# A change to a kernel

A Trainium2 kernel in raw Bass. Each change is traced through the code before it is run; then its result is given, and at the end why.

## The inputs

From the reference program:

~~~python
kernel_name = 'mk_gnn_resnorm_d1_gnn_r32_89f8e5'
_drawn_inputs = setup_inputs
def setup_inputs(seed: int=0):
    np.random.seed(seed)
    _w = jnp.asarray
    def _rec_inputs():
        import jax
        import jax.numpy as jnp
        _gk = jax.random.key(seed)
        x = -0.0002117 + 1 * jax.random.normal(jax.random.fold_in(_gk, 1), (10000, 512), jnp.float32)
        src = jax.random.randint(jax.random.fold_in(_gk, 2), (10000,), 0, 10000, jnp.int32)
        dst = jnp.minimum((10000 * jax.random.uniform(jax.random.fold_in(_gk, 3), (10000,)) ** 2.0).astype(jnp.int32), 9999)
        _o = jnp.argsort(dst, stable=True)
        src = src[_o]
        dst = dst[_o]
        return (x, src, dst)
    x, src, dst = _rec_inputs()
    def _L0_gnn_setup():
        import jax, jax.numpy as jnp
        import numpy as np
        from functools import partial
        N_NODES = 50000
        N_EDGES = 5000
        D = 512
        N_LAYERS = 8
        LN_EPS = 1e-05
        def _layer_norm(x, g, b):
            mu = jnp.mean(x, axis=-1, keepdims=True)
            var = jnp.mean(jnp.square(x - mu), axis=-1, keepdims=True)
            return (x - mu) * jax.lax.rsqrt(var + LN_EPS) * g + b
        key = jax.random.key(seed)
        ks = jax.random.split(key, 4)
        features = jax.random.normal(ks[0], (N_NODES, D), dtype=jnp.float32)
        src = jax.random.randint(ks[1], (N_EDGES,), 0, N_NODES, dtype=jnp.int64)
        dst = jax.random.randint(ks[2], (N_EDGES,), 0, N_NODES, dtype=jnp.int64)
        Ws = jax.random.normal(ks[3], (N_LAYERS, D, D), dtype=jnp.float32) * (1.0 / np.sqrt(D))
        bs = jnp.zeros((N_LAYERS, D), dtype=jnp.float32)
        ln_g = jnp.ones((N_LAYERS, D), dtype=jnp.float32)
        ln_b = jnp.zeros((N_LAYERS, D), dtype=jnp.float32)
        return {'features': features, 'src': src, 'dst': dst, 'Ws': Ws, 'bs': bs, 'ln_g': ln_g, 'ln_b': ln_b}
    _L0_gnn_all = _L0_gnn_setup()
    _L0_gnn_in = {k: v for k, v in _L0_gnn_all.items() if k in ('Ws', 'bs', 'ln_g', 'ln_b')}
    del _L0_gnn_all
    return {'x': x, 'src': src, 'dst': dst, 'L0_gnn_Ws': _L0_gnn_in['Ws'], 'L0_gnn_bs': _L0_gnn_in['bs'], 'L0_gnn_ln_g': _L0_gnn_in['ln_g'], 'L0_gnn_ln_b': _L0_gnn_in['ln_b']}
def setup_inputs(seed=0):
    import zlib
    import numpy as np
    out = dict(_drawn_inputs(seed))
    spreads = {'L0_gnn_bs': (0.0, 0.1), 'L0_gnn_ln_g': (1.0, 0.2), 'L0_gnn_ln_b': (0.0, 0.1)}
    factors = {}
    for name, (base, spread) in spreads.items():
        noise = np.random.default_rng([zlib.crc32(name.encode()), seed]).standard_normal(out[name].shape)
        drawn = base * np.exp(spread * noise) if base else spread * noise
        out[name] = jnp.asarray(drawn.astype(out[name].dtype))
    for name, factor in factors.items():
        out[name] = (out[name] * factor).astype(out[name].dtype)
    return out
~~~

## The kernel

This version passes the check below.

~~~python
import concourse.bass as bass
from concourse import mybir
from contextlib import ExitStack
N = 10000
E = 10000
D = 512
LAYERS = 8
EPS = 1e-5
P = 128
KB = D // P
ET = P - 1
NE = 80
NR = 80
PADDED = NR * P
GS = 5
UN = 2 * GS
FS = 4
COLS = 8
C_LAST, C_MID, C_NIN, C_NINM, C_NOUT, C_ROW = range(6)
PRIME = 8
f32, f32r, i32, bf16 = mybir.dt.float32, mybir.dt.float32r, mybir.dt.int32, mybir.dt.bfloat16
ALU = mybir.AluOpType
ACT = mybir.ActivationFunctionType
def done(n):
    return n + PRIME
def build(nc, x, src, dst, Ws, bs, ln_g, ln_b, out):
    hbuf = nc.dram_tensor("h_rows", (PADDED, D), f32).ap()
    ntab_d = nc.dram_tensor("node_table", (PADDED, COLS), f32).ap()
    ctx = ExitStack()
    with ctx:
        def sb(n, s, d=f32):
            return ctx.enter_context(nc.sbuf_tensor(n, s, d))
        def sem(n):
            return ctx.enter_context(nc.semaphore(n))
        agg_t = sb("agg_t", [P, KB, PADDED])
        w_hi = sb("w_hi", [P, KB, D], f32r)
        w_lo = sb("w_lo", [P, KB, D], f32r)
        w_raw = sb("w_raw", [P, 2, D])
        b_rows = sb("b_rows", [2, D], f32r)
        zcol = sb("zcol", [P, KB])
        b_raw = w_raw
        bet = sb("bet", [P, D])
        s_hi = sb("s_hi", [P, 2, KB, P], f32r)
        s_lo = sb("s_lo", [P, 2, KB, P], f32r)
        b_high = s_hi[0:2, 0, :, :].rearrange("p a b -> p (a b)")
        rows = sb("rows", [P, GS, D])
        gam = rows[:, 4, :]
        sel = sb("sel", [P, 2, P])
        iota = sb("iota", [P, P])
        ones2 = sb("ones2", [2, P], f32r)
        negm = sb("negm", [2, 1])
        idx_now = sb("idx_now", [P, NE + GS], i32)
        idx_h = sb("idx_h", [P, NE + GS], i32)
        idx_f = sb("idx_f", [P, NR], i32)
        wgt_m = sb("wgt_m", [P, NE + 2])
        wgt_l = sb("wgt_l", [P, NE + 2])
        rel_m = sb("rel_m", [P, NE + 2])
        rel_l = sb("rel_l", [P, NE + 2])
        q0_m = sb("q0_m", [1, NE], i32)
        q0_l = sb("q0_l", [1, NE], i32)
        counts = sb("counts", [1, 2], i32)
        slot = sb("slot", [P, UN], i32)
        slot2 = sb("slot2", [P, 2 * FS], i32)
        stats = sb("stats", [P, FS, 6])
        mv = sb("mv", [P, FS, 2])
        var = sb("var", [P, FS])
        rstd = sb("rstd", [P, FS])
        mhalf = sb("mhalf", [P, 1])
        ps_a = [ctx.enter_context(nc.psum_tensor(f"ps_a{i}", [P, KB, P], f32)) for i in range(2)]
        ps_y = [ctx.enter_context(nc.psum_tensor(f"ps_y{i}", [P, D], f32)) for i in range(2)]
        ps_s = [ctx.enter_context(nc.psum_tensor(f"ps_s{i}", [P, D], f32)) for i in range(2)]
        class Space:
            at = 0
        def part(shape, d=f32):
            size = 1
            for v in shape[1:]:
                size *= v
            words = size * (2 if d is bf16 else 4) // 4
            flat = agg_t[:, :, :].rearrange("p k n -> p (k n)")[0:shape[0], Space.at:Space.at + words]
            Space.at += words
            if d is not f32:
                flat = flat.bitcast(d)
            if len(shape) == 3:
                flat = flat.rearrange("p (a b) -> p a b", b=shape[2])
            return flat
        src_i = part([P, NE], i32)
        dst_i = part([P, NE], i32)
        hilo_i = part([P, 4, NE], i32)
        hilo = part([P, 4, NE], bf16)
        iota_b = part([P, P], bf16)
        hot = [part([P, NE, n], bf16) for n in (NR, P, NR, P)]
        zero_bf = part([P, P], bf16)
        zero_row = part([P, D])
        node_i = part([NR, P], i32)
        iota_i = part([P, P], i32)
        valid = part([NR, P])
        outs, ins = part([NR, P]), part([NR, P])
        act_l, act_m = part([NR, P]), part([NR, P])
        row_sums = part([NR, 2])
        scan_l, scan_m = part([NR, P]), part([NR, P])
        before = part([NR, 2])
        totals = part([P, 2])
        ones_np = part([NR, P])
        lower = part([NR, NR])
        ntab = part([NR, P, COLS])
        t1, t2, t3 = part([NR, P]), part([NR, P]), part([NR, P])
        r1, r2 = part([NR, P]), part([NR, P])
        fidx = part([NR, P])
        ident = part([P, P])
        pick = part([P, P])
        dtab = part([P, NE, COLS])
        stab = part([P, NE, COLS])
        dslot = part([P, FS, COLS])
        sslot = part([P, FS, COLS])
        q0b = part([P, 2, NE])
        cnt_f, cnt_i, cnt_i2 = part([1, 2]), part([1, 2], i32), part([1, 2], i32)
        Space.at = 0
        xs = part([P, FS, D])
        hf = part([P, FS, D])
        of = part([P, FS, D])
        hot_ok = sem("one_hots_made")
        hist_ok = sem("histograms_done")
        deg_ok = sem("degrees_clipped")
        pow_ok = sem("norms_made")
        sums_ok = sem("row_sums_made")
        pre_ok = sem("prefix_done")
        fid_ok = sem("final_index_made")
        fidt_ok = sem("final_index_transposed")
        table_ok = sem("node_table_made")
        kept_ok = sem("all_table_rows_kept")
        pick_ok = sem("first_ranks_spread")
        v_step = sem("vector_steps")
        p_step = sem("pool_setup_steps")
        rows_clear = sem("zero_row_made")
        h_clear = sem("h_cleared")
        nt_st = sem("node_table_stored")
        tick = sem("pool_ticks")
        cp_idx = sem("index_copied")
        tg_d = [sem(f"dst_row_in{k}") for k in range(FS)]
        tg_s = [sem(f"src_row_in{k}") for k in range(FS)]
        tg_cp = sem("table_rows_kept")
        setup_ok = sem("setup_done")
        g_in = [sem(f"rows_gathered{k}") for k in range(GS)]
        sel_ok = sem("selection_made")
        ix_ok = sem("gather_indices_ready")
        now_ok = sem("indices_switched")
        agg_ok = sem("tile_summed")
        ev_ok = sem("sums_kept")
        edge_ok = sem("first_column_added")
        raw_in = [sem(f"w_chunk_in{k}") for k in range(2)]
        b_in = sem("bias_in")
        gb_in = sem("gamma_beta_in")
        w_ok = sem("w_chunk_split")
        b_ok = sem("bias_split")
        hi_ok = sem("high_half_made")
        lo_ok = sem("low_half_made")
        y_ok = sem("product_done")
        st_ok = sem("stats_made")
        act_tick = sem("act_ticks")
        dve_tick = sem("dve_ticks")
        mv_ok = sem("mean_var_made")
        var_ok = sem("var_eps_made")
        rs_ok = sem("rstd_made")
        t_ok = sem("centred")
        u_ok = sem("normalised")
        h_ok = sem("gelu_done")
        h_st = [sem(f"h_stored{k}") for k in range(2)]
        pe_tick = sem("pe_ticks")
        sp_tick = sem("sp_ticks")
        wh_ok = sem("w_high_made")
        bh_ok = sem("bias_high_made")
        v_tail = sem("tail_cleared")
        zero_ok = sem("column_cleared")
        xf_in = [sem(f"x_tile_in{k}") for k in range(FS)]
        hf_in = [sem(f"h_tile_in{k}") for k in range(FS)]
        f_sum = sem("residual_added")
        f_st = sem("final_stats")
        f_mv = sem("final_mean_var")
        f_ve = sem("final_var_eps")
        f_rs = sem("final_rstd")
        f_o = sem("final_rows_made")
        o_st = [sem(f"out_stored{k}") for k in range(FS)]
        o_last = sem("out_tail_stored")
        block = ctx.enter_context(nc.Block())
        def tile_counts(eng):
            eng.wait_ge(setup_ok, 1)
            mid = eng.value_load(counts[0:1, 0:1], min_val=2, max_val=NR // 2)
            last = eng.value_load(counts[0:1, 1:2], min_val=2, max_val=NR // 2)
            return mid, last, mid * 2, last * 2
        FULL = N // P
        TAIL = N - FULL * P
        FLOOP = FULL // FS * FS
        @block.sync
        def _(sp):
            sp.dma_start(src_i, src).then_inc(h_st[0], 16)
            sp.dma_start(dst_i, dst).then_inc(h_st[1], 16)
            sp.wait_ge(rows_clear, 1)
            sp.dma_start(hbuf.rearrange("(a p) n -> p a n", p=P),
                         zero_row.unsqueeze(1).to_broadcast([P, NR, D])).then_inc(h_clear, 16)
            sp.wait_ge(table_ok, 1)
            sp.dma_start(ntab_d.rearrange("(a b) c -> a b c", b=P), ntab).then_inc(nt_st, 16)
            sp.wait_ge(h_clear, 16)
            pairs_m, pairs_l, nbm, nbl = tile_counts(sp)
            def layer(L, pairs):
                base = L * nbm
                for q in range(KB):
                    sp.wait_ge(w_ok, done(L * KB + q - 1))
                    sp.sem_inc(sp_tick, 1)
                    if q == 0:
                        sp.wait_ge(b_ok, done(L))
                        sp.sem_inc(sp_tick, 1)
                    sp.dma_start(w_raw[:, q % 2, :], Ws[bass.ds(L, 1), q * P:(q + 1) * P, :]
                                 .rearrange("a p n -> p (a n)")).then_inc(raw_in[q % 2], 16)
                sp.wait_ge(w_ok, done(L * KB + KB))
                sp.sem_inc(sp_tick, 1)
                sp.dma_start(b_raw[0:2, 0, :], bs[bass.ds(L, 1), :].rearrange("a n -> (a n)")
                             .partition_broadcast(2)).then_inc(b_in, 16)
                sp.wait_ge(u_ok, done(base))
                sp.sem_inc(sp_tick, 1)
                sp.wait_ge(agg_ok, done(L * NE + NE))
                sp.sem_inc(sp_tick, 1)
                sp.dma_start(gam, ln_g[bass.ds(L, 1), :].rearrange("a n -> (a n)")
                             .partition_broadcast(P)).then_inc(gb_in, 16)
                sp.dma_start(bet[:, :], ln_b[bass.ds(L, 1), :].rearrange("a n -> (a n)")
                             .partition_broadcast(P)).then_inc(gb_in, 16)
                with sp.Fori(0, pairs) as pair:
                    c = pair * 2
                    for k in range(2):
                        j = base + c
                        sp.wait_ge(h_ok, done(j + k + 1))
                        sp.sem_inc(sp_tick, 1)
                        sp.dma_start(hbuf[bass.ds((c + k) * P, P), :], rows[:, 2 + k, :])\
                          .then_inc(h_st[k], 16)
            with sp.Fori(0, LAYERS - 1) as L:
                layer(L, pairs_m)
            layer(LAYERS - 1, pairs_l)
            sp.wait_ge(lo_ok, done((LAYERS - 1) * nbm + nbl))
            sp.sem_inc(sp_tick, 1)
            def load(t, k, n):
                if not isinstance(t, int):
                    sp.wait_ge(f_o, done(t + k - FS + 1))
                    sp.sem_inc(sp_tick, 1)
                sp.dma_start(xs[0:n, k, :], x[bass.ds((t + k) * P, n), :]).then_inc(xf_in[k], 16)
            def store(t, k, n):
                sp.wait_ge(f_o, done(t + k + 1))
                sp.sem_inc(sp_tick, 1)
                sp.dma_start(out[bass.ds((t + k) * P, n), :], of[0:n, k, :])\
                  .then_inc(o_st[k] if n == P else o_last, 16)
            for k in range(FS):
                load(0, k, P)
            with sp.Fori(0, (FLOOP - FS) // FS) as group:
                t = group * FS
                for k in range(FS):
                    store(t, k, P)
                    load(t + FS, k, P)
            for k in range(FS):
                store(FLOOP - FS, k, P)
                if FLOOP + k < FULL:
                    sp.dma_start(xs[:, k, :], x[(FLOOP + k) * P:(FLOOP + k + 1) * P, :]).then_inc(xf_in[k], 16)
                elif FLOOP + k == FULL:
                    sp.dma_start(xs[0:TAIL, k, :], x[FULL * P:N, :]).then_inc(xf_in[k], 16)
            for k in range(FULL - FLOOP):
                store(FLOOP, k, P)
            store(FLOOP, FULL - FLOOP, TAIL)
            for k in range(FS):
                sp.wait_ge(o_st[k], 16 * (FLOOP // FS + (FLOOP + k < FULL)))
            sp.wait_ge(o_last, 16)
        @block.gpsimd
        def _(pool):
            g = nc.gpsimd
            for s in (rs_ok, var_ok, cp_idx, lo_ok):
                pool.sem_inc(s, PRIME)
            g.memset(zero_row, 0.0).then_inc(rows_clear, 1)
            g.iota(node_i, pattern=[[1, P]], base=0, channel_multiplier=P).then_inc(p_step, 1)
            g.iota(iota_i, pattern=[[1, P]], base=0, channel_multiplier=0).then_inc(p_step, 1)
            g.memset(mhalf[:, :], -0.5).then_inc(p_step, 1)
            g.memset(ones_np, 1.0).then_inc(p_step, 1)
            g.memset(lower, 1.0).then_inc(p_step, 1)
            g.memset(ident, 0.0).then_inc(p_step, 1)
            g.memset(pick, 1.0).then_inc(p_step, 1)
            g.memset(negm[:, :], -1.0).then_inc(p_step, 1)
            pool.wait_ge(p_step, 8)
            g.affine_select(out=lower, in_=lower, compare_op=ALU.is_gt, fill=0.0, base=0,
                            pattern=[[1, NR]], channel_multiplier=-1).then_inc(p_step, 1)
            g.affine_select(out=ident, in_=ident, compare_op=ALU.not_equal, fill=1.0, base=0,
                            pattern=[[-1, P]], channel_multiplier=1).then_inc(p_step, 1)
            g.affine_select(out=pick, in_=pick, compare_op=ALU.is_equal, fill=0.0, base=-(ET - 1),
                            pattern=[[0, P]], channel_multiplier=1).then_inc(p_step, 1)
            g.affine_select(out=negm[:, :], in_=negm[:, :], compare_op=ALU.not_equal, fill=0.0, base=0,
                            pattern=[[0, 1]], channel_multiplier=1).then_inc(p_step, 1)
            pool.wait_ge(nt_st, 16)
            with pool.Fori(0, NE // (2 * FS)) as group:
                i = group * (2 * FS)
                for half in range(2):
                    own = slice(half * FS, half * FS + FS)
                    pool.wait_ge(tg_cp, done(2 * (i + (half - 1) * FS)))
                    pool.sem_inc(tick, 1)
                    g.tensor_copy(slot[:, own], dst_i[:, bass.ds(i + half * FS, FS)]).then_inc(cp_idx, 1)
                    g.tensor_copy(slot2[:, own], src_i[:, bass.ds(i + half * FS, FS)]).then_inc(cp_idx, 1)
                    pool.wait_ge(cp_idx, done(group * 4 + half * 2 + 2))
                    pool.sem_inc(tick, 1)
                    for k in range(FS):
                        n = half * FS + k
                        pool.wait_ge(tg_cp, done(2 * (i + n - FS + 1)))
                        pool.sem_inc(tick, 1)
                        g.indirect_dma_start(out=dslot[:, k, :], out_offset=None, in_=ntab_d[:, :],
                                             in_offset=bass.IndirectOffsetOnAxis(ap=slot[:, n:n + 1], axis=0))\
                         .then_inc(tg_d[k], 16)
                        g.indirect_dma_start(out=sslot[:, k, :], out_offset=None, in_=ntab_d[:, :],
                                             in_offset=bass.IndirectOffsetOnAxis(ap=slot2[:, n:n + 1], axis=0))\
                         .then_inc(tg_s[k], 16)
            pairs_m, pairs_l, nbm, nbl = tile_counts(pool)
            def sum_stage(L, table):
                with pool.Fori(0, NE // UN) as group:
                    i = L * NE + group * UN
                    for k in range(UN):
                        if k % GS == 0:
                            pool.wait_ge(ix_ok, L * (NE // GS + 1) + group * 2 + k // GS + 1)
                            pool.sem_inc(tick, 1)
                        pool.wait_ge(agg_ok, done(i + k - GS + 1))
                        pool.sem_inc(tick, 1)
                        g.indirect_dma_start(out=rows[:, k % GS, :], out_offset=None, in_=table[:, :],
                                             in_offset=bass.IndirectOffsetOnAxis(ap=slot[:, k:k + 1], axis=0))\
                         .then_inc(g_in[k % GS], 16)
            def low(j, c, k):
                pool.wait_ge(hi_ok, done(j + 1))
                pool.sem_inc(tick, 1)
                g.tensor_tensor(s_lo[:, k, :, :], agg_t[:, :, bass.ds(c * P, P)], s_hi[:, k, :, :].bitcast(f32),
                                ALU.subtract).then_inc(lo_ok, 1)
            def inverse(j, k):
                pool.wait_ge(mv_ok, done(j + 1))
                pool.sem_inc(tick, 1)
                g.tensor_scalar(var[:, k:k + 1], mv[:, k, 1:2], EPS, None, ALU.add).then_inc(var_ok, 1)
                pool.wait_ge(var_ok, done(j + 1))
                g.tensor_tensor(rstd[:, k:k + 1], var[:, k:k + 1], mhalf[:, :], ALU.pow).then_inc(rs_ok, 1)
            def w_stage(L, pairs):
                base, nb = L * nbm, pairs * 2
                low(base, 0, 0)
                with pool.Fori(0, pairs - 1) as pair:
                    c = pair * 2
                    for k in range(2):
                        low(base + c + k + 1, c + k + 1, 1 - k)
                        inverse(base + c + k, k)
                low(base + nb - 1, nb - 1, 1)
                inverse(base + nb - 2, 0)
                inverse(base + nb - 1, 1)
            def stored(n):
                for k in range(2):
                    pool.wait_ge(h_st[k], 16 + n * 8)
                    pool.sem_inc(tick, 1)
            sum_stage(0, x)
            w_stage(0, pairs_m)
            with pool.Fori(1, LAYERS - 1) as L:
                stored(L * nbm)
                sum_stage(L, hbuf)
                w_stage(L, pairs_m)
            stored((LAYERS - 1) * nbm)
            sum_stage(LAYERS - 1, hbuf)
            w_stage(LAYERS - 1, pairs_l)
            stored((LAYERS - 1) * nbm + nbl)
            IDX1 = 4 * NE // (2 * FS)
            def gather(t, k, n):
                if not isinstance(t, int) or t > 0:
                    pool.wait_ge(f_sum, done(t + k - FS + 1))
                    pool.sem_inc(tick, 1)
                g.tensor_copy(slot[:, k:k + 1], idx_f[:, bass.ds(t + k, 1)]).then_inc(cp_idx, 1)
                pool.wait_ge(cp_idx, done(IDX1 + t + k + 1))
                pool.sem_inc(tick, 1)
                g.indirect_dma_start(out=hf[0:n, k, :], out_offset=None, in_=hbuf[:, :],
                                     in_offset=bass.IndirectOffsetOnAxis(ap=slot[0:n, k:k + 1], axis=0))\
                 .then_inc(hf_in[k], 16)
            def rstd_of(t, k, n):
                pool.wait_ge(f_mv, done(t + k + 1))
                pool.sem_inc(tick, 1)
                g.tensor_scalar(var[0:n, k:k + 1], mv[0:n, k, 1:2], EPS, None, ALU.add).then_inc(f_ve, 1)
                pool.wait_ge(f_ve, done(t + k + 1))
                g.tensor_tensor(rstd[0:n, k:k + 1], var[0:n, k:k + 1], mhalf[0:n, :], ALU.pow).then_inc(f_rs, 1)
            for s in (f_ve, f_rs):
                pool.sem_inc(s, PRIME)
            for k in range(FS):
                gather(0, k, P)
            with pool.Fori(0, (FLOOP - FS) // FS) as group:
                t = group * FS
                for k in range(FS):
                    gather(t + FS, k, P)
                    rstd_of(t, k, P)
            for k in range(FS):
                if FLOOP + k <= FULL:
                    gather(FLOOP, k, P if FLOOP + k < FULL else TAIL)
                rstd_of(FLOOP - FS, k, P)
            for k in range(FULL - FLOOP):
                rstd_of(FLOOP, k, P)
            rstd_of(FLOOP, FULL - FLOOP, TAIL)
        @block.vector
        def _(dve):
            v = nc.vector
            for s in (tg_cp, w_ok, b_ok, mv_ok, t_ok, u_ok, edge_ok, st_ok, f_sum, f_st, f_mv, f_o):
                dve.sem_inc(s, PRIME)
            steps = [0]
            def link(ins, *also):
                steps[0] += 1
                ins.then_inc(v_step, 1)
                dve.wait_ge(v_step, steps[0])
            link(v.memset(zero_bf, 0.0))
            link(v.memset(ones2[:, :].bitcast(f32), 1.0))
            link(v.memset(ntab, 0.0))
            link(v.memset(q0b, 0.0))
            link(v.memset(zcol[:, :], 0.0))
            dve.wait_ge(h_st[0], 16)
            dve.wait_ge(h_st[1], 16)
            for n, e in enumerate((src_i, dst_i)):
                link(v.tensor_scalar(hilo_i[:, 2 * n, :], e, 7, None, ALU.logical_shift_right))
                link(v.tensor_scalar(hilo_i[:, 2 * n + 1, :], e, P - 1, None, ALU.bitwise_and))
            link(v.tensor_copy(hilo, hilo_i))
            link(v.memset(idx_now[:, NE:], 0.0))
            link(v.memset(idx_h[:, NE:], 0.0))
            link(v.tensor_scalar(idx_now[:, 0:NE], src_i, float(N - 1), None, ALU.min))
            dve.wait_ge(p_step, 12)
            link(v.tensor_copy(iota[:, :], iota_i))
            link(v.tensor_copy(iota_b, iota_i))
            for n, h in enumerate(hot):
                w = h.shape[2]
                v.tensor_tensor(h, iota_b[:, 0:w].unsqueeze(1).to_broadcast([P, NE, w]),
                                hilo[:, n, :].unsqueeze(2).to_broadcast([P, NE, w]), ALU.is_equal)\
                 .then_inc(hot_ok, 1)
            link(v.tensor_scalar(valid, node_i, float(N), None, ALU.is_lt))
            dve.wait_ge(hist_ok, 2)
            link(v.tensor_copy(outs, ps_s[0][0:NR, 0:P]))
            link(v.tensor_copy(ins, ps_s[1][0:NR, 0:P]))
            v.tensor_scalar(t1, outs, 1.0, None, ALU.max).then_inc(deg_ok, 1)
            v.tensor_scalar(t2, ins, 1.0, None, ALU.max).then_inc(deg_ok, 1)
            link(v.scalar_tensor_tensor(act_l, ins, 0.0, valid, ALU.is_gt, ALU.mult))
            link(v.scalar_tensor_tensor(act_m, outs, 0.0, act_l, ALU.is_gt, ALU.mult))
            link(v.tensor_tensor_scan(scan_l, ones_np, act_l, 0.0, ALU.mult, ALU.add))
            link(v.tensor_tensor_scan(scan_m, ones_np, act_m, 0.0, ALU.mult, ALU.add))
            v.tensor_copy(row_sums[:, 0:1], scan_l[:, P - 1:P]).then_inc(sums_ok, 1)
            v.tensor_copy(row_sums[:, 1:2], scan_m[:, P - 1:P]).then_inc(sums_ok, 1)
            dve.wait_ge(pre_ok, 2)
            link(v.tensor_copy(before, ps_s[0][0:NR, 0:2]))
            link(v.tensor_copy(totals, ps_s[1][:, 0:2]))
            c_last, c_mid = ntab[:, :, C_LAST], ntab[:, :, C_MID]
            link(v.scalar_tensor_tensor(c_last, scan_l, before[:, 0:1], act_l, ALU.add, ALU.subtract))
            link(v.scalar_tensor_tensor(c_mid, scan_m, before[:, 1:2], act_m, ALU.add, ALU.subtract))
            link(v.scalar_tensor_tensor(t3, c_mid, totals[0:NR, 1:2], act_l, ALU.subtract, ALU.mult))
            link(v.tensor_scalar(ntab[:, :, C_ROW], t3, totals[0:NR, 1:2], None, ALU.add))
            link(v.scalar_tensor_tensor(t3, c_last, totals[0:NR, 0:1], act_l, ALU.subtract, ALU.mult))
            v.tensor_scalar(fidx, t3, totals[0:NR, 0:1], None, ALU.add).then_inc(fid_ok, 1)
            dve.wait_ge(pow_ok, 2)
            for deg, root in ((t1, r1), (t2, r2)):
                link(v.reciprocal(root, root))
                link(v.tensor_tensor(deg, deg, root, ALU.mult))
                link(v.tensor_tensor(deg, deg, root, ALU.mult))
                link(v.tensor_scalar(deg, deg, -0.5, 1.5, ALU.mult, ALU.add))
            link(v.tensor_tensor(ntab[:, :, C_NOUT], t1, r1, ALU.mult))
            link(v.tensor_tensor(t2, t2, r2, ALU.mult))
            link(v.tensor_tensor(ntab[:, :, C_NIN], t2, valid, ALU.mult))
            link(v.tensor_tensor(ntab[:, :, C_NINM], t2, act_m, ALU.mult))
            v.engine_nop().then_inc(table_ok, 1)
            link(v.tensor_scalar(cnt_f, totals[0:1, :], float(2 * P), None, ALU.add))
            link(v.tensor_copy(cnt_i, cnt_f))
            link(v.tensor_scalar(cnt_i2, cnt_i, 8, None, ALU.logical_shift_right))
            link(v.tensor_scalar(counts[0:1, 0:1], cnt_i2[:, 1:2], 2.0, None, ALU.max))
            link(v.tensor_scalar(counts[0:1, 1:2], cnt_i2[:, 0:1], 2.0, None, ALU.max))
            dve.wait_ge(fidt_ok, 1)
            link(v.tensor_copy(idx_f[:, :], ps_s[0][:, 0:NR]))
            with dve.Fori(0, NE // FS) as group:
                i = group * FS
                for k in range(FS):
                    for got, one, kept in ((tg_d, dslot, dtab), (tg_s, sslot, stab)):
                        dve.wait_ge(got[k], i * 4 + 16)
                        dve.sem_inc(dve_tick, 1)
                        v.tensor_copy(kept[:, bass.ds(i + k, 1), :], one[:, k:k + 1, :]).then_inc(tg_cp, 1)
            dve.wait_ge(tg_cp, done(2 * NE))
            v.engine_nop().then_inc(kept_ok, 1)
            link(v.tensor_tensor(wgt_m[:, 0:NE], dtab[:, :, C_NINM], stab[:, :, C_NOUT], ALU.mult))
            link(v.tensor_tensor(wgt_l[:, 0:NE], dtab[:, :, C_NIN], stab[:, :, C_NOUT], ALU.mult))
            link(v.memset(wgt_m[:, NE:NE + 2], 0.0))
            link(v.memset(wgt_l[:, NE:NE + 2], 0.0))
            link(v.memset(rel_m[:, NE:NE + 2], 0.0))
            link(v.memset(rel_l[:, NE:NE + 2], 0.0))
            link(v.tensor_copy(idx_h[:, 0:NE], stab[:, :, C_ROW]))
            dve.wait_ge(pick_ok, 2)
            for n, (c, rel, q0) in enumerate(((C_MID, rel_m, q0_m), (C_LAST, rel_l, q0_l))):
                link(v.tensor_copy(q0b[:, n, 1:NE], ps_s[n][:, 0:NE - 1]))
                link(v.tensor_tensor(rel[:, 0:NE], dtab[:, :, c], q0b[:, n, :], ALU.subtract))
                link(v.tensor_copy(q0[:, :], q0b[0:1, n, :]))
            v.engine_nop().then_inc(setup_ok, 1)
            pairs_m, pairs_l, nbm, nbl = tile_counts(dve)
            SB = NE + 2
            def select(L, i, k, rel, wgt):
                v.tensor_scalar(sel[:, k % 2, :], iota[:, :], rel[:, bass.ds(i, 1)], wgt[:, bass.ds(i, 1)],
                                ALU.is_equal, ALU.mult).then_inc(sel_ok, 1)
            def indices(t, half):
                v.tensor_copy(slot[:, half * GS:half * GS + GS], idx_now[:, bass.ds(t, GS)]).then_inc(ix_ok, 1)
            def zero_tail(nb):
                v.tensor_copy(agg_t[:, :, bass.ds((nb - 2) * P, 2 * P)],
                              zcol[:, :].unsqueeze(2).to_broadcast([P, KB, 2 * P])).then_inc(v_tail, 1)
            def sum_stage(L, rel, wgt, q0):
                base = L * nbm
                dve.wait_ge(lo_ok, done(base))
                dve.sem_inc(dve_tick, 1)
                v.memset(agg_t[:, :, 0:1], 0.0).then_inc(zero_ok, 1)
                indices(0, 0)
                for k in range(2):
                    select(L, k, k, rel, wgt)
                for q in range(KB):
                    with dve.Fori(q * (NE // UN // KB), (q + 1) * (NE // UN // KB)) as group:
                        t = group * UN
                        i = L * NE + t
                        for k in range(UN):
                            r0 = dve.value_load(q0[0:1, bass.ds(t + k, 1)], min_val=0, max_val=N)
                            dve.wait_ge(ev_ok, done(i + k))
                            dve.wait_ge(edge_ok, done(i + k))
                            dve.sem_inc(dve_tick, 1)
                            dve.wait_ge(agg_ok, done(i + k + 1))
                            col = agg_t[:, :, bass.ds(r0, 1)]
                            v.tensor_tensor(col, ps_a[k % 2][:, :, 0:1], col, ALU.add).then_inc(edge_ok, 1)
                            select(L, t + k + 2, k, rel, wgt)
                            if k % GS == 0:
                                indices(t + k + GS, 1 - k // GS)
                    if q == 0:
                        dve.wait_ge(y_ok, done(base))
                        dve.sem_inc(dve_tick, 1)
                    dve.wait_ge(raw_in[q % 2], (L * 2 + q // 2 + 1) * 16)
                    dve.sem_inc(dve_tick, 1)
                    v.tensor_copy(w_hi[:, q, :], w_raw[:, q % 2, :]).then_inc(wh_ok, 1)
                    dve.wait_ge(wh_ok, L * KB + q + 1)
                    v.tensor_tensor(w_lo[:, q, :], w_raw[:, q % 2, :], w_hi[:, q, :].bitcast(f32), ALU.subtract)\
                     .then_inc(w_ok, 1)
                v.tensor_copy(idx_now[:, :], idx_h[:, :]).then_inc(now_ok, 1)
                dve.wait_ge(b_in, (L + 1) * 16)
                dve.sem_inc(dve_tick, 1)
                v.tensor_copy(b_high, b_raw[0:2, 0, :]).then_inc(bh_ok, 1)
                dve.wait_ge(bh_ok, L + 1)
                v.scalar_tensor_tensor(b_rows[:, :], b_high.bitcast(f32), negm[:, :], b_raw[0:2, 0, :],
                                       ALU.mult, ALU.add).then_inc(b_ok, 1)
            def norm(j, k):
                dve.wait_ge(y_ok, done(j + 1))
                v.bn_stats(stats[:, k, :], ps_y[k][:, :]).then_inc(st_ok, 1)
                dve.wait_ge(st_ok, done(j + 1))
                dve.sem_inc(dve_tick, 1)
                v.bn_aggr(mv[:, k, :], stats[:, k, :]).then_inc(mv_ok, 1)
                dve.wait_ge(h_ok, done(j - 1))
                dve.wait_ge(mv_ok, done(j + 1))
                dve.sem_inc(dve_tick, 1)
                v.scalar_tensor_tensor(rows[:, k, :], ps_y[k][:, :], mv[:, k, 0:1], gam,
                                       ALU.subtract, ALU.mult).then_inc(t_ok, 1)
                dve.wait_ge(t_ok, done(j + 1))
                dve.sem_inc(dve_tick, 1)
                dve.wait_ge(rs_ok, done(j + 1))
                v.scalar_tensor_tensor(rows[:, k, :], rows[:, k, :], rstd[:, k:k + 1], bet[:, :],
                                       ALU.mult, ALU.add).then_inc(u_ok, 1)
            def w_stage(L, pairs):
                base, nb = L * nbm, pairs * 2
                dve.wait_ge(gb_in, (L + 1) * 32)
                dve.sem_inc(dve_tick, 1)
                with dve.Fori(0, pairs) as pair:
                    for k in range(2):
                        norm(base + pair * 2 + k, k)
            zero_tail(nbm)
            with dve.Fori(0, LAYERS - 1) as L:
                sum_stage(L, rel_m, wgt_m, q0_m)
                w_stage(L, pairs_m)
            dve.wait_ge(lo_ok, done((LAYERS - 1) * nbm))
            dve.sem_inc(dve_tick, 1)
            zero_tail(nbl)
            sum_stage(LAYERS - 1, rel_l, wgt_l, q0_l)
            w_stage(LAYERS - 1, pairs_l)
            def add(t, k, n):
                for arrived in (xf_in, hf_in):
                    dve.wait_ge(arrived[k], t * (16 // FS) + 16)
                    dve.sem_inc(dve_tick, 1)
                v.tensor_tensor(xs[0:n, k, :], xs[0:n, k, :], hf[0:n, k, :], ALU.add).then_inc(f_sum, 1)
                dve.wait_ge(f_sum, done(t + k + 1))
                v.bn_stats(stats[0:n, k, :], xs[0:n, k, :]).then_inc(f_st, 1)
                dve.wait_ge(f_st, done(t + k + 1))
                dve.sem_inc(dve_tick, 1)
                v.bn_aggr(mv[0:n, k, :], stats[0:n, k, :]).then_inc(f_mv, 1)
            def result(t, k, n, first=False):
                dve.wait_ge(f_mv, done(t + k + 1))
                dve.sem_inc(dve_tick, 1)
                dve.wait_ge(f_rs, done(t + k + 1))
                dve.sem_inc(dve_tick, 1)
                if not first:
                    dve.wait_ge(o_st[k], t * (16 // FS))
                    dve.sem_inc(dve_tick, 1)
                v.tensor_scalar(of[0:n, k, :], xs[0:n, k, :], mv[0:n, k, 0:1], rstd[0:n, k:k + 1],
                                ALU.subtract, ALU.mult).then_inc(f_o, 1)
            add(0, 0, P)
            for k in range(FS):
                add((k + 1) // FS * FS, (k + 1) % FS, P)
                result(0, k, P, first=True)
            with dve.Fori(1, FLOOP // FS - 1) as group:
                t = group * FS
                for k in range(FS):
                    add(t + (k + 1) // FS * FS, (k + 1) % FS, P)
                    result(t, k, P)
            for n in range(FLOOP - FS, FULL + 1):
                k = n % FS
                if n < FULL:
                    add((n + 1) // FS * FS, (n + 1) % FS, P if n + 1 < FULL else TAIL)
                result(n - k, k, P if n < FULL else TAIL)
        @block.scalar
        def _(act):
            a = nc.scalar
            for s in (ev_ok, hi_ok, h_ok):
                act.sem_inc(s, PRIME)
            act.wait_ge(deg_ok, 2)
            a.activation(r1, t1, ACT.Sqrt).then_inc(pow_ok, 1)
            a.activation(r2, t2, ACT.Sqrt).then_inc(pow_ok, 1)
            act.preload_act_table(ACT.Gelu)
            pairs_m, pairs_l, nbm, nbl = tile_counts(act)
            def hold(s, n):
                act.wait_ge(s, n)
                act.sem_inc(act_tick, 1)
            def sum_stage(L, q0):
                hold(lo_ok, done(L * nbm))
                with act.Fori(0, NE // UN) as group:
                    t = group * UN
                    for k in range(UN):
                        i = L * NE + t
                        r0 = act.value_load(q0[0:1, bass.ds(t + k, 1)], min_val=0, max_val=N)
                        hold(agg_ok, done(i + k + 1))
                        hold(edge_ok, done(i + k + 1))
                        a.activation(agg_t[:, :, bass.ds(r0 + 1, P - 1)], ps_a[k % 2][:, :, 1:P], ACT.Copy)\
                         .then_inc(ev_ok, 1)
            def high(j, c, k):
                hold(y_ok, done(j - 1))
                a.activation(s_hi[:, k, :, :], agg_t[:, :, bass.ds(c * P, P)], ACT.Copy).then_inc(hi_ok, 1)
            def gelu(j, j_pair, k):
                hold(u_ok, done(j + 1))
                hold(h_st[k], j_pair * 8 + 16)
                a.activation(rows[:, 2 + k, :], rows[:, k, :], ACT.Gelu).then_inc(h_ok, 1)
            def w_stage(L, pairs):
                base, nb = L * nbm, pairs * 2
                hold(edge_ok, done(L * NE + NE))
                hold(ev_ok, done(L * NE + NE))
                hold(b_ok, done(L + 1))
                high(base, 0, 0)
                high(base + 1, 1, 1)
                with act.Fori(0, pairs - 1) as pair:
                    c = pair * 2
                    for k in range(2):
                        j = base + c
                        high(j + k + 2, c + k + 2, k)
                        gelu(j + k, j, k)
                for k in range(2):
                    gelu(base + nb - 2 + k, base + nb - 2, k)
            with act.Fori(0, LAYERS - 1) as L:
                sum_stage(L, q0_m)
                w_stage(L, pairs_m)
            sum_stage(LAYERS - 1, q0_l)
            w_stage(LAYERS - 1, pairs_l)
        @block.tensor
        def _(pe):
            mm = nc.tensor.matmul
            for s in (agg_ok, y_ok):
                pe.sem_inc(s, PRIME)
            for n in range(2):
                pe.wait_ge(hot_ok, 2 * n + 2)
                acc = ps_s[n][0:NR, 0:P]
                mm(acc, zero_bf[:, 0:NR], zero_bf, start=True, stop=False)
                with pe.Fori(0, NE // 16) as group:
                    for k in range(16):
                        i = group * 16 + k
                        mm(acc, hot[2 * n][:, bass.ds(i, 1), :].rearrange("p a b -> p (a b)"),
                           hot[2 * n + 1][:, bass.ds(i, 1), :].rearrange("p a b -> p (a b)"),
                           start=False, stop=False)
                mm(acc, zero_bf[:, 0:NR], zero_bf, start=False, stop=True).then_inc(hist_ok, 1)
            pe.wait_ge(sums_ok, 2)
            mm(ps_s[0][0:NR, 0:2], lower, row_sums, start=True, stop=True).then_inc(pre_ok, 1)
            mm(ps_s[1][:, 0:2], ones_np, row_sums, start=True, stop=True).then_inc(pre_ok, 1)
            pe.wait_ge(fid_ok, 1)
            nc.tensor.transpose(ps_s[0][:, 0:NR], fidx, ident[0:NR, 0:NR]).then_inc(fidt_ok, 1)
            pe.wait_ge(kept_ok, 1)
            mm(ps_s[0][:, 0:NE], pick, dtab[:, :, C_MID], start=True, stop=True).then_inc(pick_ok, 1)
            mm(ps_s[1][:, 0:NE], pick, dtab[:, :, C_LAST], start=True, stop=True).then_inc(pick_ok, 1)
            pairs_m, pairs_l, nbm, nbl = tile_counts(pe)
            def sum_stage(L):
                with pe.Fori(0, NE // UN) as group:
                    for k in range(UN):
                        i = L * NE + group * UN
                        pe.wait_ge(g_in[k % GS], (L * (NE // GS) + group * 2 + k // GS + 1) * 16)
                        pe.sem_inc(pe_tick, 1)
                        pe.wait_ge(sel_ok, i + L * 2 + k + 1)
                        pe.sem_inc(pe_tick, 1)
                        pe.wait_ge(ev_ok, done(i + k - 1))
                        pe.wait_ge(edge_ok, done(i + k - 1))
                        pe.sem_inc(pe_tick, 1)
                        for b in range(KB):
                            m = mm(ps_a[k % 2][:, b, :], rows[:, k % GS, b * P:(b + 1) * P], sel[:, k % 2, :],
                                   start=True, stop=True)
                        m.then_inc(agg_ok, 1)
            def w_stage(L, pairs):
                base, nb = L * nbm, pairs * 2
                pe.wait_ge(w_ok, done(L * KB + KB))
                pe.sem_inc(pe_tick, 1)
                pe.wait_ge(b_ok, done(L + 1))
                pe.sem_inc(pe_tick, 1)
                with pe.Fori(0, pairs) as pair:
                    c = pair * 2
                    for k in range(2):
                        j = base + c
                        pe.wait_ge(lo_ok, done(j + k + 1))
                        pe.sem_inc(pe_tick, 1)
                        pe.wait_ge(t_ok, done(j + k - 1))
                        pe.sem_inc(pe_tick, 1)
                        mm(ps_y[k][:, :], ones2[:, :], b_rows[:, :], start=True, stop=False)
                        for b in range(KB):
                            for s, w in ((s_hi, w_hi), (s_hi, w_lo), (s_lo, w_hi)):
                                last = s is s_lo and b == KB - 1
                                m = mm(ps_y[k][:, :], s[:, k, b, :], w[:, b, :], start=False, stop=last)
                        m.then_inc(y_ok, 1)
            with pe.Fori(0, LAYERS - 1) as L:
                sum_stage(L)
                w_stage(L, pairs_m)
            sum_stage(LAYERS - 1)
            w_stage(LAYERS - 1, pairs_l)
def kernel(x, src, dst, L0_gnn_Ws, L0_gnn_bs, L0_gnn_ln_g, L0_gnn_ln_b):
    import numpy as np
    import concourse.bacc as bacc
    from concourse.bass_utils import run_bass_kernel_spmd as run
    def tiles(e):
        flat = np.full(NE * ET, N, e.dtype)
        flat[:E] = e
        laid = np.full((P, NE), N, e.dtype)
        laid[:ET] = flat.reshape(NE, ET).T
        return laid
    arrays = {"in_x": np.ascontiguousarray(x), "in_src": tiles(np.asarray(src)), "in_dst": tiles(np.asarray(dst)),
              "in_Ws": np.ascontiguousarray(L0_gnn_Ws), "in_bs": np.ascontiguousarray(L0_gnn_bs),
              "in_ln_g": np.ascontiguousarray(L0_gnn_ln_g), "in_ln_b": np.ascontiguousarray(L0_gnn_ln_b)}
    nc = bacc.Bacc("TRN2", target_bir_lowering=False, num_devices=1)
    args = [nc.dram_tensor(k, v.shape, mybir.dt.from_np(v.dtype), kind="ExternalInput").ap()
            for k, v in arrays.items()]
    args.append(nc.dram_tensor("out_0", (N, D), f32, kind="ExternalOutput").ap())
    build(nc, *args)
    return run(nc, [arrays], core_ids=[0]).results[0]["out_0"]
~~~

## The check

Each version is built for the chip and then run in the instruction-level simulator with its race detector on. The run must end, and the outputs must be finite and agree with the reference within bounds. A version can fail by a data race, a semaphore race, a deadlock, NaN or inf, wrong values, a read of memory that it has not written, or a refusal by the build. The simulator fills memory that was never written with NaN and refuses most reads of bytes that still belong to an earlier tile.

## Change 1, to the kernel above

~~~diff
--- before.py
+++ after.py
@@ -336,12 +336,12 @@
             def w_stage(L, pairs):
                 base, nb = L * nbm, pairs * 2
                 low(base, 0, 0)
+                low(base + 1, 1, 1)
                 with pool.Fori(0, pairs - 1) as pair:
                     c = pair * 2
                     for k in range(2):
-                        low(base + c + k + 1, c + k + 1, 1 - k)
+                        low(base + c + k + 2, c + k + 2, k)
                         inverse(base + c + k, k)
-                low(base + nb - 1, nb - 1, 1)
                 inverse(base + nb - 2, 0)
                 inverse(base + nb - 1, 1)
             def stored(n):
@@ -359,38 +359,43 @@
             w_stage(LAYERS - 1, pairs_l)
             stored((LAYERS - 1) * nbm + nbl)
             IDX1 = 4 * NE // (2 * FS)
-            def gather(t, k, n):
+            def indices(t, half):
+                g.tensor_copy(slot2[:, half * FS:half * FS + FS], idx_f[:, bass.ds(t, FS)]).then_inc(cp_idx, 1)
+                pool.wait_ge(cp_idx, done(IDX1 + t // FS + 1) if isinstance(t, int) else done(IDX1 + 1) + t // FS)
+                pool.sem_inc(tick, 1)
+            def gather(t, k, n, half):
                 if not isinstance(t, int) or t > 0:
                     pool.wait_ge(f_sum, done(t + k - FS + 1))
                     pool.sem_inc(tick, 1)
-                g.tensor_copy(slot[:, k:k + 1], idx_f[:, bass.ds(t + k, 1)]).then_inc(cp_idx, 1)
-                pool.wait_ge(cp_idx, done(IDX1 + t + k + 1))
-                pool.sem_inc(tick, 1)
                 g.indirect_dma_start(out=hf[0:n, k, :], out_offset=None, in_=hbuf[:, :],
-                                     in_offset=bass.IndirectOffsetOnAxis(ap=slot[0:n, k:k + 1], axis=0))\
+                                     in_offset=bass.IndirectOffsetOnAxis(
+                                         ap=slot2[0:n, half * FS + k:half * FS + k + 1], axis=0))\
                  .then_inc(hf_in[k], 16)
             def rstd_of(t, k, n):
-                pool.wait_ge(f_mv, done(t + k + 1))
-                pool.sem_inc(tick, 1)
-                g.tensor_scalar(var[0:n, k:k + 1], mv[0:n, k, 1:2], EPS, None, ALU.add).then_inc(f_ve, 1)
                 pool.wait_ge(f_ve, done(t + k + 1))
                 g.tensor_tensor(rstd[0:n, k:k + 1], var[0:n, k:k + 1], mhalf[0:n, :], ALU.pow).then_inc(f_rs, 1)
-            for s in (f_ve, f_rs):
-                pool.sem_inc(s, PRIME)
+            pool.sem_inc(f_rs, PRIME)
+            indices(0, 0)
             for k in range(FS):
-                gather(0, k, P)
-            with pool.Fori(0, (FLOOP - FS) // FS) as group:
-                t = group * FS
+                gather(0, k, P, 0)
+            def group_of(t, half):
+                indices(t + FS, half)
                 for k in range(FS):
-                    gather(t + FS, k, P)
+                    gather(t + FS, k, P, half)
                     rstd_of(t, k, P)
+            LATER = FLOOP // FS - 2
+            group_of(0, 1)
+            with pool.Fori(0, LATER // 2) as group:
+                for half in range(2):
+                    group_of((group * 2 + half + 1) * FS, half)
+            group_of(LATER * FS, 0) if LATER % 2 else None
+            indices(FLOOP, 1)
             for k in range(FS):
                 if FLOOP + k <= FULL:
-                    gather(FLOOP, k, P if FLOOP + k < FULL else TAIL)
+                    gather(FLOOP, k, P if FLOOP + k < FULL else TAIL, 1)
                 rstd_of(FLOOP - FS, k, P)
-            for k in range(FULL - FLOOP):
-                rstd_of(FLOOP, k, P)
-            rstd_of(FLOOP, FULL - FLOOP, TAIL)
+            for k in range(FULL - FLOOP + 1):
+                rstd_of(FLOOP, k, P if FLOOP + k < FULL else TAIL)
         @block.vector
         def _(dve):
             v = nc.vector
@@ -503,21 +508,22 @@
                 indices(0, 0)
                 for k in range(2):
                     select(L, k, k, rel, wgt)
-                for q in range(KB):
-                    with dve.Fori(q * (NE // UN // KB), (q + 1) * (NE // UN // KB)) as group:
+                def tiles(first, end):
+                    with dve.Fori(first, end) as group:
                         t = group * UN
                         i = L * NE + t
                         for k in range(UN):
                             r0 = dve.value_load(q0[0:1, bass.ds(t + k, 1)], min_val=0, max_val=N)
-                            dve.wait_ge(ev_ok, done(i + k))
                             dve.wait_ge(edge_ok, done(i + k))
                             dve.sem_inc(dve_tick, 1)
-                            dve.wait_ge(agg_ok, done(i + k + 1))
+                            dve.wait_ge(ev_ok, done(i + k + 1))
                             col = agg_t[:, :, bass.ds(r0, 1)]
                             v.tensor_tensor(col, ps_a[k % 2][:, :, 0:1], col, ALU.add).then_inc(edge_ok, 1)
                             select(L, t + k + 2, k, rel, wgt)
                             if k % GS == 0:
                                 indices(t + k + GS, 1 - k // GS)
+                for q in range(KB):
+                    tiles(q, q + 1)
                     if q == 0:
                         dve.wait_ge(y_ok, done(base))
                         dve.sem_inc(dve_tick, 1)
@@ -527,14 +533,16 @@
                     dve.wait_ge(wh_ok, L * KB + q + 1)
                     v.tensor_tensor(w_lo[:, q, :], w_raw[:, q % 2, :], w_hi[:, q, :].bitcast(f32), ALU.subtract)\
                      .then_inc(w_ok, 1)
-                v.tensor_copy(idx_now[:, :], idx_h[:, :]).then_inc(now_ok, 1)
+                tiles(KB, KB + 1)
                 dve.wait_ge(b_in, (L + 1) * 16)
                 dve.sem_inc(dve_tick, 1)
                 v.tensor_copy(b_high, b_raw[0:2, 0, :]).then_inc(bh_ok, 1)
                 dve.wait_ge(bh_ok, L + 1)
                 v.scalar_tensor_tensor(b_rows[:, :], b_high.bitcast(f32), negm[:, :], b_raw[0:2, 0, :],
                                        ALU.mult, ALU.add).then_inc(b_ok, 1)
-            def norm(j, k):
+                tiles(KB + 1, NE // UN)
+                v.tensor_copy(idx_now[:, :], idx_h[:, :]).then_inc(now_ok, 1)
+            def centre(j, k):
                 dve.wait_ge(y_ok, done(j + 1))
                 v.bn_stats(stats[:, k, :], ps_y[k][:, :]).then_inc(st_ok, 1)
                 dve.wait_ge(st_ok, done(j + 1))
@@ -545,6 +553,7 @@
                 dve.sem_inc(dve_tick, 1)
                 v.scalar_tensor_tensor(rows[:, k, :], ps_y[k][:, :], mv[:, k, 0:1], gam,
                                        ALU.subtract, ALU.mult).then_inc(t_ok, 1)
+            def scale(j, k):
                 dve.wait_ge(t_ok, done(j + 1))
                 dve.sem_inc(dve_tick, 1)
                 dve.wait_ge(rs_ok, done(j + 1))
@@ -554,9 +563,15 @@
                 base, nb = L * nbm, pairs * 2
                 dve.wait_ge(gb_in, (L + 1) * 32)
                 dve.sem_inc(dve_tick, 1)
-                with dve.Fori(0, pairs) as pair:
+                centre(base, 0)
+                with dve.Fori(0, pairs - 1) as pair:
+                    j = base + pair * 2
                     for k in range(2):
-                        norm(base + pair * 2 + k, k)
+                        centre(j + k + 1, 1 - k)
+                        scale(j + k, k)
+                centre(base + nb - 1, 1)
+                scale(base + nb - 2, 0)
+                scale(base + nb - 1, 1)
             zero_tail(nbm)
             with dve.Fori(0, LAYERS - 1) as L:
                 sum_stage(L, rel_m, wgt_m, q0_m)
@@ -621,7 +636,7 @@
                         i = L * NE + t
                         r0 = act.value_load(q0[0:1, bass.ds(t + k, 1)], min_val=0, max_val=N)
                         hold(agg_ok, done(i + k + 1))
-                        hold(edge_ok, done(i + k + 1))
+                        hold(ev_ok, done(i + k))
                         a.activation(agg_t[:, :, bass.ds(r0 + 1, P - 1)], ps_a[k % 2][:, :, 1:P], ACT.Copy)\
                          .then_inc(ev_ok, 1)
             def high(j, c, k):
@@ -651,6 +666,15 @@
                 w_stage(L, pairs_m)
             sum_stage(LAYERS - 1, q0_l)
             w_stage(LAYERS - 1, pairs_l)
+            act.sem_inc(f_ve, PRIME)
+            def add_eps(t, k, n):
+                hold(f_mv, done(t + k + 1))
+                a.activation(var[0:n, k:k + 1], mv[0:n, k, 1:2], ACT.Copy, bias=EPS).then_inc(f_ve, 1)
+            with act.Fori(0, FLOOP // FS) as group:
+                for k in range(FS):
+                    add_eps(group * FS, k, P)
+            for k in range(FULL - FLOOP + 1):
+                add_eps(FLOOP, k, P if FLOOP + k < FULL else TAIL)
         @block.tensor
         def _(pe):
             mm = nc.tensor.matmul
~~~

### Trace

1. The diff, hunk by hunk.
- Pool `w_stage`: `low` runs two tiles ahead; touches `s_lo`, `lo_ok`, `hi_ok`.
- Pool final phase: one copy of four index columns into halves of `slot2`; `cp_idx` counts groups; `EPS` add leaves Pool; `f_ve` prime leaves Pool.
- DVE `sum_stage`: `tiles(first, end)`; first-column add now waits `ev_ok` of its own tile; the `agg_ok` wait goes.
- DVE bias and `idx_now` placement: bias split after group 4, index switch last.
- DVE `norm` split into `centre` and `scale`, interleaved.
- ACT `sum_stage`: waits `ev_ok` of the previous tile instead of `edge_ok` of its own.
- ACT tail: `add_eps` writes `var`, increments `f_ve`.

2. `low` two ahead. Does `low(base+c+k+2, ..., k)` overwrite `s_lo[:, k]` while PE still reads it for tile j = base+c+k? `low` waits `hi_ok` done(j+3), which is `high(j+2)`, and that holds `y_ok, done(j+1)`: the product of tile j is finished. The read of `s_hi` is covered by the same `hi_ok`. Coverage with nb=24: 0, 1, then 2 to 23 from eleven trips. Every tile once, counts in order.

3. Deadlock in the W stage, tiles relative to base. ACT: high 0, 1, then high 2, gelu 0, high 3, gelu 1. Pool: low 0, 1, low 2, inverse 0, low 3, inverse 1. DVE: centre 0, centre 1, scale 0, centre 2, scale 1. PE tile 0 needs lo 1, tile 1 needs lo 2 and `t_ok` base count: both available. high 2 needs y 1, so low 2 runs, then inverse 0 needs `mv_ok` 1 from centre 0. centre 1 needs y 2, scale 0 needs `rs_ok` 1, gelu 0 needs `u_ok` 1, high 3 needs y 2, low 3 follows. centre 2 needs y 3 (lo 3, `t_ok` 1) and `h_ok` 1 from gelu 0, whose scale 0 is already issued. A middle trip has the same shape. At the end centre(nb-1) needs `h_ok` nb-2 from gelu nb-3, whose scale ran in the last trip; inverse nb-2 and nb-1 then need only centres. No cycle.

4. Reuse inside `centre`/`scale`. bn_stats of j+2 overwrites `stats[:, k]`, read by bn_aggr j, whose `mv_ok` was waited in centre j. bn_aggr j+2 overwrites `mv[:, k]`: its DVE reader was waited by `t_ok` in scale j, its Pool reader by `rs_ok` in scale j. `rows[:, k]` is rewritten after `wait_ge(h_ok, done(j - 1))`, so gelu j-2 has read it. `rstd[:, k]` of j+2 is written after `mv_ok` j+3, and that bn_aggr sits behind scale j in DVE's strict FIFO and behind a wait on the bn_stats that followed it. `ps_y[k]` is freed by `t_ok`, after both reads. In-place scale waits `t_ok` of its own tile.

5. The central swap: ACT for tile i writes columns r0+1 to r0+127, then DVE adds column r0. Can ACT of tile i+1 now run beside DVE of tile i on the same column? `q0` of a tile is the rank of edge 126 of the previous tile, and ranks come from an exclusive scan in node order, looked up for sorted destinations, hence never fall. DVE i touches r0; ACT i+1 starts at r0'+1 with r0' ≥ r0. Example r0=40, r0'=95: column 40 against 96 to 222, disjoint; with r0'=40, column 40 against 41 onward, disjoint. DVE i+1 adds at r0', last written by ACT i or DVE i; it waits `ev_ok` i+2 and `edge_ok` i+1. ACT i+1 overwriting ACT i's surplus is ordered by `hold(ev_ok, done(i + k))`. Values agree too: column r0 is never overwritten after receiving sums.

6. PSUM banks there. ACT i and DVE i read `ps_a[k % 2]`; the Trainium skill's page "PSUM — Partial Sum Buffer" says two engines on one bank and quadrant collide, even reading. DVE waits `ev_ok` done(i+k+1), so ACT i has finished. ACT i+1 uses the other tensor, each a full 2 KiB bank. PE refills for tile T after `ev_ok` and `edge_ok` reach T-1, so both readers of T-2 are done. The bank stays exclusive.

7. Removed `agg_ok` wait on DVE. It also guarded `sel[:, k % 2, :]` for tile t+k+2 and `slot`. `ev_ok` i+k+1 follows ACT's `hold(agg_ok, done(i + k + 1))`, so PE has consumed the selection and the gather. At k=0 `indices(t+5, 1)` overwrites slots 5 to 9, used by tiles up to t-1, already summed. Equivalent by transitivity.

8. Layer start: ACT no longer waits for DVE's add before writing. Column 0 memset is disjoint from ACT's columns 1 onward. `zero_tail` precedes the selects in DVE FIFO, and `sel_ok` reaches ACT through PE and `agg_ok`. Tile 0's add reads column 0 after the same chain. Old readers: ACT holds `lo_ok` for the whole previous layer, and each `low` had waited `hi_ok`, so its own `high` is covered too.

9. Group split: q=0..3 cover groups 0 to 3, then 4, then 5 to 7: eight, each once. `y_ok` done(base) still precedes the first weight write. Bias: SP issues `b_in` after `w_ok` KB, given by q=3, so the wait ends. `b_high` lies in `s_hi[0:2, 0]`; old PE reads are past by `y_ok`, old Pool reads by `lo_ok`, and `high` waits `b_ok`. `idx_now` switches after the last `indices(80, ...)`, whose columns 80 to 84 exist. The next layer reads it after the whole W stage.

10. Final indices. FULL=78, TAIL=16, FLOOP=76, LATER=17. IDX1=40 equals the setup's ten groups of four increments. indices(0)→41, indices(4)→42; loop group 0 half 0: t=4, indices(8, 0) waits 41+2=43; last loop t=64, indices(68, 1)→58; then group_of(68, 0): 72→59; indices(76, 1)→60. Each count matches its own copy. Columns 76 to 79 fit NR=80. Does half 0 get overwritten by indices(8) while gathers 0 to 3 read it? Gathers 4 to 7 waited `f_sum` 1 to 4, each after `hf_in`. The pattern repeats, including 76 over 68. `t // FS` on a loop expression is new; the printed lines do not show its definition.

11. `add_eps`: a Copy activation with immediate bias gives variance plus EPS; the ScalarE page defines `func(scale * in + bias)`, with Copy in every table set. Trips: 76+3=79, matching 79 `f_mv`. `var[:, k]` of n+4 follows `f_mv` n+5, after DVE's result(n) waited `f_rs` n+1, so Pool's pow has read it. `mv[:, k]` is rewritten after the same chain through `f_ve`. Pool's `rstd` write reaches back through `f_ve` to `f_mv`, behind the older result. `f_ve` is primed once, by ACT, and only ACT increments it.

12. Weighing: no ordering, count or bound fails. The riskiest access is ACT's write for tile i+1 beside DVE's add for tile i, closed by rank monotonicity; `dve.wait_ge(ev_ok, done(i + k + 1))` orders that add after ACT's write for tile i. Residual doubt lies in the builder's handling of `t // FS` and of the immediate bias. The forecast is that the version passes.

Verdict before the run: it passes the check (chance of passing: 86 in 100).

### Result

The version passed the check.

## Why change 1 passed

A near version failed with a data race:

~~~text
RaceCondition: Single-core race (core 0)
WRITE(agg_t) without proper synchronization with prior op WRITE(agg_t) which is Activation instruction #3, but this WRITE is only synchronized with Activation instructions through #2.
Prior Instruction I-4959 : ACT Activation out=[dt.float32@agg_t_set:R[Activation_tmp_4957][[40960, 128], [10240, 4], [1, 127]]] in=[dt.float32@ps_a0_set+1:[[512, 128], [128, 4], [1, 127]], 0, 1, 0] func=ActivationFunctionType.Copy  update:S[sums_kept]++1
[cut]
~~~

From that version to this one:

~~~diff
--- before.py
+++ after.py
@@ -637,4 +637,5 @@
                         r0 = act.value_load(q0[0:1, bass.ds(t + k, 1)], min_val=0, max_val=N)
                         hold(agg_ok, done(i + k + 1))
+                        hold(ev_ok, done(i + k))
                         a.activation(agg_t[:, :, bass.ds(r0 + 1, P - 1)], ps_a[k % 2][:, :, 1:P], ACT.Copy)\
                          .then_inc(ev_ok, 1)
~~~

The place most easily broken is the edge-sum stage. ScalarE no longer waits `hold(edge_ok, done(i + k + 1))`, so its write of columns r0+1 to r0+127 for one tile may run beside VectorE's add into column r0 of the tile before. Those two are disjoint because the ranks in `q0` never fall.

Successive ScalarE writes do overlap, however: each covers 127 columns, and the next tile overwrites the surplus of the last. In this version `hold(ev_ok, done(i + k))` makes each write wait for the completion of the one before.

The near version lacks exactly that line. Its message names a WRITE of `agg_t` whose prior op is the Activation with `update:S[sums_kept]++1`, that is, `ev_ok`; the later WRITE is synchronized with Activation instructions only through #2, and the prior is #3. The later instruction's name is cut; likely it is the next tile's Activation, since the one added line orders that pair. VectorE's add has its own wait, `dve.wait_ge(ev_ok, done(i + k + 1))`, in both versions.

The deciding rule, from the message and the one added line: TensorE's matmuls apart, an overlapping write needs a wait that covers the earlier write's completion, or an explicit drain, even on one engine. In the earlier kernel the protection was transitive: `edge_ok` of tile i+k, whose add came after a VectorE wait on `ev_ok` done(i+k).

On a chip. No chip run of this version is shown, and a pass in the simulator leaves that open.

The trace in hindsight. The forecast was right. Step 5 decided it: disjoint columns across the two engines, and "ACT i+1 overwriting ACT i's surplus is ordered by `hold(ev_ok, done(i + k))`", the line the near version lacks. Step 12 is incomplete rather than wrong: it credits rank order and VectorE's wait and leaves out ScalarE's own. Recounted: index waits 41, 42, 43, 58, 59 and 60 before `done`'s offset, 79 `add_eps` calls, eight groups of edge tiles; all agree with the code. The pass settles for this build and simulator the two doubts left open, `t // FS` on a loop expression in step 10 and `bias=EPS` in step 11.

To carry over. When a cross-engine wait is replaced, check which same-engine overlap it also ordered through the other engine: here consecutive ScalarE writes to overlapping columns needed their own wait on `ev_ok`.
